# A change to a kernel

A Trainium2 kernel in raw Bass. Each change is traced through the code before it is run; then its result is given, and at the end why.

## The inputs

From the reference program:

~~~python
kernel_name = 'mk_seq_preln_d1_jaxref_r4_71f852'
_drawn_inputs = setup_inputs
def setup_inputs(seed: int=0):
    np.random.seed(seed)
    _w = jnp.asarray
    def _L0_attn_setup():
        import jax, jax.numpy as jnp
        import numpy as np
        D_MODEL = 256
        N_HEADS = 16
        D_K = D_MODEL // N_HEADS
        SEQ = 1024
        BATCH = 2
        LOCAL_WINDOW = 128
        SCALE = 1.0 / float(np.sqrt(D_K))
        INIT = 1.0 / float(np.sqrt(D_MODEL))
        def _local_mask(seq_len: int) -> jnp.ndarray:
            i = jnp.arange(seq_len)[:, None]
            j = jnp.arange(seq_len)[None, :]
            return (j <= i) & (j >= i - LOCAL_WINDOW)
        key = jax.random.key(seed)
        ks = jax.random.split(key, 9)
        mk = lambda k: jax.random.normal(k, (D_MODEL, D_MODEL), dtype=jnp.float32) * INIT
        return {'x': jax.random.normal(ks[0], (BATCH, SEQ, D_MODEL), dtype=jnp.float32), 'Wq': mk(ks[1]), 'bq': jnp.zeros((D_MODEL,), jnp.float32), 'Wk': mk(ks[2]), 'bk': jnp.zeros((D_MODEL,), jnp.float32), 'Wv': mk(ks[3]), 'bv': jnp.zeros((D_MODEL,), jnp.float32), 'Wo': mk(ks[4]), 'bo': jnp.zeros((D_MODEL,), jnp.float32)}
    _L0_attn_in = _L0_attn_setup()
    def _L0_ffn_setup():
        import jax, jax.numpy as jnp
        import numpy as np
        key = jax.random.key(seed)
        kx, kw = jax.random.split(key)
        x = jax.random.normal(kx, (32, 1024, 256), dtype=jnp.float32)
        weight = jax.random.normal(kw, (256, 256), dtype=jnp.float32) * 0.01
        return {'x': x, 'weight': weight}
    _L0_ffn_in = _L0_ffn_setup()
    _d = {'L0_attn_x': _L0_attn_in['x'], 'L0_attn_Wq': _L0_attn_in['Wq'], 'L0_attn_bq': _L0_attn_in['bq'], 'L0_attn_Wk': _L0_attn_in['Wk'], 'L0_attn_bk': _L0_attn_in['bk'], 'L0_attn_Wv': _L0_attn_in['Wv'], 'L0_attn_bv': _L0_attn_in['bv'], 'L0_attn_Wo': _L0_attn_in['Wo'], 'L0_attn_bo': _L0_attn_in['bo'], 'L0_ffn_weight': _L0_ffn_in['weight']}
    _x0 = _d['L0_attn_x']
    _d['L0_attn_x'] = jax.random.normal(jax.random.fold_in(jax.random.key(seed), 1), (8, 1024, 256), dtype=_x0.dtype)
    del _x0
    return _d
def setup_inputs(seed=0):
    import zlib
    import numpy as np
    out = dict(_drawn_inputs(seed))
    spreads = {'L0_attn_bq': (0.0, 0.539),
     'L0_attn_bk': (0.0, 0.8),
     'L0_attn_bv': (0.0, 0.1),
     'L0_attn_bo': (0.0, 0.1)}
    factors = {}
    for name, (base, spread) in spreads.items():
        noise = np.random.default_rng([zlib.crc32(name.encode()), seed]).standard_normal(out[name].shape)
        drawn = base * np.exp(spread * noise) if base else spread * noise
        out[name] = jnp.asarray(drawn.astype(out[name].dtype))
    for name, factor in factors.items():
        out[name] = (out[name] * factor).astype(out[name].dtype)
    return out
~~~

## The kernel

This version passes the check below. Parts that the changes do not touch are left out, as marked.

~~~python
from contextlib import ExitStack
import concourse.bass as bass
from concourse import mybir
F32 = mybir.dt.float32
F32R = mybir.dt.float32r
BF16 = mybir.dt.bfloat16
ACT = mybir.ActivationFunctionType
ALU = mybir.AluOpType
AX = mybir.AxisListType
P = 128
H = 16
DK = 16
D = H * DK
C = D // P
HB = H // C
TILES = 8
PAIRS = TILES // 2
ROWS = TILES * P
QB = 32
WIN = QB + P
SCALE = 0.25
EPS = 1e-5
SPREAD = 1e-9
MASKED = -1e30
SUMS = 3 * DK + 1
SC_FILLS = 8
MX_GROUPS = ((0, 1, 2), (3, 4, 5), (6, 7))
MXG = len(MX_GROUPS)
PV_GROUPS = ((0,), (1,), (2, 3))
def build(nc, x, wq_t, wk_t, wv_t, wo_t, wf_t, bq_c, bk_c, bv_c, bo_r, out):
    BATCHES = x.shape[0]
    LAST = BATCHES - 1
    NT = BATCHES * TILES
# ... lines 34 to 36 left out
    with ExitStack() as ctx:
        def sb(name, shape, dt=F32):
            return ctx.enter_context(nc.sbuf_tensor(name, shape, dt))
        def bank(name):
            return ctx.enter_context(nc.psum_tensor(name, [P, 512], F32))
        def sem(name):
            return ctx.enter_context(nc.semaphore(name))
        w_hi = {n: sb(f"wh_{n}", [P, C, D], F32R) for n in "qkvo"}
        w_lo = {n: sb(f"wl_{n}", [P, C, D], F32R) for n in "qkvo"}
        w_sign = sb("w_sign", [P, C, D], F32R)
        bq = sb("bq", [P, C])
        bk = sb("bk", [P, C])
        bv = sb("bv", [P, C])
        bvs = sb("bvs", [P, C])
        bo = sb("bo", [P, D])
        ident = sb("ident", [P, P])
        ident16 = sb("ident16", [P, P], BF16)
        ones = sb("ones", [P, P])
        edges = sb("edges", [P, 2, QB], BF16)
        window0 = sb("window0", [P, P // QB, WIN], BF16)
        half = sb("half", [P, 2])
# ... lines 58 to 72 left out
        q_stack = sb("q_stack", [P, HB, ROWS], F32R)
        k_stack = sb("k_stack", [P, H, 4 * P], F32R)
        k_max = sb("k_max", [P, HB, P + ROWS], BF16)
        v_ones = sb("v_ones", [P, TILES, H, 2 * DK])
        vsum = sb("vsum", [P, D])
# ... lines 78 to 100 left out
        def banks(name):
            return ctx.enter_context(nc.psum_tensor(name, [P, 2, 512], F32))
        sc_banks = banks("sc")
        sc_bank = [sc_banks[:, 0, :], sc_banks[:, 1, :]]
        mx_banks = banks("mx")
        pv_bank = bank("pv")
        ga = bank("ga")
        gb = bank("gb")
        gc = bank("gc")
        w_loaded = {n: sem(f"w_loaded_{n}") for n in "qkvof"}
        b_loaded = sem("b_loaded")
# ... lines 112 to 119 left out
        memset_done = sem("memset_done")
        q_zeroed, k_zeroed = sem("q_zeroed"), sem("k_zeroed")
        ones_done = sem("ones_done")
        ones_stacked = sem("ones_stacked")
        windows_done = sem("windows_done")
        pool_setup = sem("pool_setup")
        w_hi_done = sem("w_hi_done")
        w_lo_done = sem("w_lo_done")
# ... lines 128 to 130 left out
        nm1_done, nmr1_done = sem("nm1_done"), sem("nmr1_done")
# ... lines 132 to 134 left out
        v_filled, v_done, vsum_step = map(sem, ("v_filled", "v_done", "vsum_step"))
# ... lines 136 to 149 left out
        def wait(eng, s, n):
            if n > 0:
                eng.wait_ge(s, n)
        def halves(t):
            return t % 2, t // 2
        def parts(b, t):
            def tile(shift):
                bb, tt = b + (t + shift) // TILES, (t + shift) % TILES
                if not 0 <= bb <= LAST:
                    return None
                return bb, tt
            def pair(shift):
                n = t + shift
                if n % 2:
                    return None
                bb, pp = b + n // TILES, n // 2 % PAIRS
                if not 0 <= bb <= LAST:
                    return None
                return bb, pp
# ... lines 169 to 174 left out
        def run(eng, slot):
            for b in range(BATCHES):
                for t in range(TILES):
                    slot(b, t)
            for t in range(4):
                slot(BATCHES, t)
        block = ctx.enter_context(nc.Block())
        @block.sync
        def _(sp):
            def load_x(b, p):
                i, n = halves(p)
                wait(sp, xn_done, PAIRS * b + p - 1)
                sp.dma_start(xs[:, i], x_pair[b, p]).then_inc(x_loaded[i], 16)
            def stack_q(b, p, c):
                i, _ = halves(p)
                cols = slice(2 * P * p, 2 * P * (p + 1))
                g = PAIRS * b + p
                wait(sp, sc_filled, SC_FILLS * (TILES * (b - 1) + 2 * p + 2))
                if g == 0:
                    sp.wait_ge(q_zeroed, 1)
                sp.wait_ge(q_hi_done, g + 1)
                sp.wait_ge(q_lo_done, g + 1)
                for r, src in enumerate((q_hi, q_hi, q_lo)):
                    at = 64 * c + DK * r
                    sp.dma_start(q_stack[at:at + DK, :, cols].bitcast(F32),
                                 src[:, c, :].bitcast(F32)).then_inc(q_stacked[i], 16)
            def set_k_max(b, p):
                i, _ = halves(p)
                g = PAIRS * b + p
                wait(sp, mx_filled, MXG * (TILES * (b - 1) + min(2 * p + 3, TILES)))
                sp.wait_ge(k_16_done, g + 1)
                for c in range(C):
                    sp.dma_start(k_max[64 * c:64 * c + DK, :, P + 2 * P * p:P + 2 * P * (p + 1)],
                                 k_16[:, c, :]).then_inc(k_max_set[i], 16)
            def stack_k(b, p):
                i, _ = halves(p)
                g = PAIRS * b + p
                cols = slice(2 * P * (g % 2), 2 * P * (g % 2 + 1))
                wait(sp, sc_filled, SC_FILLS * (2 * g - 2))
                if g == 0:
                    sp.wait_ge(k_zeroed, 1)
                sp.wait_ge(k_hi_done, g + 1)
                sp.wait_ge(k_lo_done, g + 1)
                for c in range(C):
                    for r, src in enumerate((k_hi, k_lo, k_hi)):
                        at = 64 * c + DK * r
                        sp.dma_start(k_stack[at:at + DK, HB * c:HB * (c + 1), cols].bitcast(F32),
                                     src[:, g % 2, c, :].bitcast(F32)).then_inc(k_stacked[i], 16)
            def stack_nmax(b, t):
                i, _ = halves(t)
                sp.wait_ge(nm_done, TILES * b + t + 1)
                at = 3 * DK
                sp.dma_start(q_stack[at:at + 65:64, :, P * t:P * (t + 1)].bitcast(F32),
                             nmax_t[:, i, :].bitcast(F32)).then_inc(nmax_stacked[i], 16)
            def load_xr(b, t):
                i, _ = halves(t)
                wait(sp, x2_done, TILES * b + t - 1)
                sp.dma_start(xr[:, i], x_tile[b, t]).then_inc(xr_loaded[i], 16)
            def slot(b, t):
                now, part = parts(b, t)
# ... lines 235 to 247 left out
                if part["ff"]:
                    bb, tt = part["ff"]
                    i, _ = halves(tt)
                    sp.wait_ge(y_done, TILES * bb + tt + 1)
                    sp.dma_start(y_tile[bb, tt], x2[:, i]).then_inc(y_stored[i], 16)
            load_x(0, 0)
            load_x(0, 1)
            load_x(0, 2)
            for c in range(C):
                stack_q(0, 0, c)
            set_k_max(0, 0)
            sp.wait_ge(ones_done, 1)
            sp.wait_ge(k_zeroed, 1)
            for c in range(C):
                at = 64 * c + 3 * DK
                sp.dma_start(k_stack[at:at + 1, HB * c:HB * (c + 1), :].bitcast(F32),
                             ones[0:HB * 4, :]).then_inc(ones_stacked, 16)
            load_x(0, 3)
            for c in range(C):
                stack_q(0, 1, c)
            set_k_max(0, 1)
            stack_k(0, 0)
            stack_nmax(0, 0)
            stack_nmax(0, 1)
            run(sp, slot)
            for i in range(2):
                sp.wait_ge(y_stored[i], 16 * (NT // 2))
        @block.gpsimd
        def _(pool):
            g = nc.gpsimd
            g.memset(half[:, :], -0.5)
            g.memset(ident[:, :], 0.0).then_inc(pool_setup, 1)
            pool.wait_ge(pool_setup, 1)
            g.affine_select(out=ident[:, :], in_=ident[:, :], compare_op=ALU.not_equal, fill=1.0, base=0,
                            pattern=[[1, P]], channel_multiplier=-1).then_inc(pool_setup, 1)
            pool.wait_ge(pool_setup, 2)
            g.tensor_copy(ident16[:, :], ident[:, :]).then_inc(consts_done, 1)
            g.memset(edges[:, :, :], 0.0)
            g.memset(window0[:, :, :], 0.0).then_inc(pool_setup, 1)
            g.memset(k_max[:, :, 0:P], 0.0).then_inc(memset_done, 1)
            g.memset(k_stack[:, :, :].bitcast(F32), 0.0).then_inc(k_zeroed, 1)
            def make_windows():
                for rg in range(C):
                    rows = slice(64 * rg, 64 * rg + QB)
                    pool.wait_ge(pool_setup, 3)
                    g.affine_select(out=edges[rows, 0, :], in_=edges[rows, 0, :], compare_op=ALU.is_ge, fill=MASKED,
                                    base=0, pattern=[[1, QB]], channel_multiplier=-1).then_inc(windows_done, 1)
                    g.affine_select(out=edges[rows, 1, :], in_=edges[rows, 1, :], compare_op=ALU.is_ge, fill=MASKED,
                                    base=0, pattern=[[-1, QB]], channel_multiplier=1).then_inc(windows_done, 1)
                    m = window0[rows, :, :]
                    for k, (base, cm, step, per) in enumerate(((0, -1, 1, 0), (P, 1, -1, 0), (-P, 0, 1, QB))):
                        pool.wait_ge(pool_setup, 3 + 2 * rg + k)
                        g.affine_select(out=m, in_=m, compare_op=ALU.is_ge, fill=MASKED, base=base,
                                        pattern=[[per, P // QB], [step, WIN]],
                                        channel_multiplier=cm).then_inc(pool_setup if k < 2 else windows_done, 1)
                pool.wait_ge(windows_done, 6)
            def rsqrt1(b, p):
                n = PAIRS * b + p
                pool.wait_ge(mv1_done, n + 1)
                g.tensor_scalar(ve1[:, :], mv1[:, :, 1], EPS, None, ALU.add).then_inc(ve1_done, 1)
                pool.wait_ge(ve1_done, n + 1)
                g.tensor_tensor(rs1[:, :], ve1[:, :], half[:, :], ALU.pow).then_inc(rs1_done, 1)
                g.tensor_scalar(nm1[:, :], mv1[:, :, 0], -1.0, None, ALU.mult).then_inc(nm1_done, 1)
                pool.wait_ge(rs1_done, n + 1)
                pool.wait_ge(nm1_done, n + 1)
                g.tensor_tensor(nmr1[:, :], nm1[:, :], rs1[:, :], ALU.mult).then_inc(nmr1_done, 1)
            def sum_v(b, p):
                pool.wait_ge(v_done, PAIRS * b + p + 1)
                for j in range(2):
                    n = TILES * b + 2 * p + j
                    v = v_ones[:, 2 * p + j, :, 0:DK]
                    s = vsum[:, :].rearrange("p (h d) -> p h d", h=H)
                    if p == 0 and j == 0:
                        wait(pool, cb_filled, b)
                        g.tensor_copy(s, v).then_inc(vsum_step, 1)
                    else:
                        pool.wait_ge(vsum_step, n)
                        g.tensor_tensor(s, s, v, ALU.add).then_inc(vsum_step, 1)
            def mask_probs(b, t, r):
                n = TILES * b + t
                pool.wait_ge(exp_done, SC_FILLS * n + 4 * (r + 1))
                if t < TILES - 1:
                    nxt = prob[:, 2 + n % 3, HB * r:HB * (r + 1), :]
                    g.affine_select(out=nxt, in_=nxt, compare_op=ALU.is_ge, fill=0.0, base=0,
                                    pattern=[[0, HB], [-1, P]], channel_multiplier=1)
                own = prob[:, n % 2, HB * r:HB * (r + 1), :]
                g.affine_select(out=own, in_=own, compare_op=ALU.is_ge, fill=0.0, base=0,
                                pattern=[[0, HB], [1, P]], channel_multiplier=-1).then_inc(prob_masked, 1)
            def add_biases(b, t):
                i, n = halves(t)
                pool.wait_ge(brow_done, b + 1)
                pool.wait_ge(xr_loaded[i], 16 * (TILES // 2 * b + n + 1))
                g.tensor_tensor(xr[:, i], xr[:, i], brow[:, :], ALU.add).then_inc(xb_done, 1)
            def rsqrt2(b, t):
                n = TILES * b + t
                pool.wait_ge(mv2_done, n + 1)
                g.tensor_scalar(ve2[:, :], mv2[:, 1:2], EPS, None, ALU.add).then_inc(ve2_done, 1)
                pool.wait_ge(ve2_done, n + 1)
                g.tensor_tensor(rs2[:, t % 2:t % 2 + 1], ve2[:, :], half[:, 0:1], ALU.pow).then_inc(rs2_done, 1)
            def slot(b, t):
# ... lines 348 to 360 left out
                if part["op"]:
                    rsqrt2(*part["op"])
            rsqrt1(0, 0)
            rsqrt1(0, 1)
            make_windows()
            rsqrt1(0, 2)
            sum_v(0, 0)
            sum_v(0, 1)
            run(pool, slot)
        @block.scalar
        def _(act):
            a = nc.scalar
            for n, w in zip("qvkof", (wq_t, wv_t, wk_t, wo_t, wf_t)):
                act.dma_start(w_raw[n], w.rearrange("(c p) n -> p c n", p=P)).then_inc(w_loaded[n], 16)
                if n == "q":
                    for dst, src in ((bq, bq_c), (bk, bk_c), (bv, bv_c), (bo, bo_r)):
                        act.dma_start(dst[:, :], src).then_inc(b_loaded, 16)
            def w_part(n):
                act.wait_ge(w_loaded[n], 16)
                a.activation(w_hi[n][:, :, :], w_raw[n], ACT.Copy).then_inc(w_hi_done, 1)
            def norm1(b, p):
                i, _ = halves(p)
                n = PAIRS * b + p
                act.wait_ge(nmr1_done, n + 1)
                wait(act, t1_filled, n)
                for j in range(2):
                    last = a.activation(xn[:, j], xs[:, i, j], ACT.Identity, bias=nmr1[:, j:j + 1], scale=rs1[:, j:j + 1])
                last.then_inc(xn_done, 1)
            def xt_part(b, p, bank=gc):
                n = PAIRS * b + p
                act.wait_ge(t1_filled, n + 1)
                wait(act, k_filled, n)
                a.activation(xt_hi[:, :, :], bank[:, :].rearrange("p (c q) -> p c q", c=C), ACT.Copy).then_inc(xt_hi_done, 1)
            def q_part(b, p, bank=gc):
                g = PAIRS * b + p
                act.wait_ge(q_filled, g + 1)
                if g > 0:
                    act.wait_ge(q_stacked[(g - 1) % 2], 96 * ((g - 1) // 2 + 1))
                for c in range(C):
                    last = a.activation(q_hi[:, c, :], bank[:, 2 * P * c:2 * P * (c + 1)], ACT.Identity, bias=bq[:, c:c + 1])
                last.then_inc(q_hi_done, 1)
            def k_part(b, p, bank=gc):
                g = PAIRS * b + p
                act.wait_ge(k_filled, g + 1)
                if g > 1:
                    act.wait_ge(k_max_set[g % 2], 32 * (g // 2))
                    act.wait_ge(k_stacked[g % 2], 96 * (g // 2))
                for c in range(C):
                    last = a.activation(k_hi[:, g % 2, c, :], bank[:, 2 * P * c:2 * P * (c + 1)], ACT.Identity, bias=bk[:, c:c + 1])
                last.then_inc(k_hi_done, 1)
            def k_16_part(b, p):
                g = PAIRS * b + p
                act.wait_ge(k_hi_done, g + 1)
                if g > 0:
                    act.wait_ge(k_max_set[(g - 1) % 2], 32 * ((g - 1) // 2 + 1))
                a.activation(k_16[:, :, :], k_hi[:, g % 2, :, :].bitcast(F32), ACT.Copy).then_inc(k_16_done, 1)
            def v_part(b, p, bank=gc):
                n = PAIRS * b + p
                act.wait_ge(v_filled, n + 1)
                wait(act, pv_filled, TILES * (b - 1) + min(2 * p + 3, TILES))
                wait(act, vsum_step, TILES * b)
                a.activation(v_ones[:, 2 * p:2 * p + 2, :, 0:DK],
                             bank[:, :].rearrange("p (t h d) -> p t h d", t=2, h=H), ACT.Copy).then_inc(v_done, 1)
# ... lines 424 to 437 left out
            def nmax_part(b, t):
                i, m = halves(t)
                n = TILES * b + t
                act.wait_ge(nm_filled, n + 1)
                wait(act, nmax_stacked[i], 16 * (TILES // 2 * b + m))
                a.activation(nmax_t[:, i, :], gb[0:H, 0:P], ACT.Copy).then_inc(nm_done, 1)
            def slot(b, t):
# ... lines 445 to 467 left out
                if part["op"]:
# ... lines 469 to 471 left out
                    wait(act, op_filled, n)
                    a.activation(ct_hi[:, :, :], gb[:, 0:D].rearrange("p (c q) -> p c q", c=C), ACT.Copy).then_inc(ct_hi_done, 1)
                if now:
                    exp(b, t, 5)
# ... lines 476 to 481 left out
                if part["pv"]:
# ... lines 483 to 485 left out
                    wait(act, ut_filled, n - 1)
                    a.activation(u[:, tt % 2, :], pv_bank[:, :], ACT.Copy).then_inc(u_done, 1)
                if now:
                    exp(b, t, 7)
                if part["tqv"]:
                    v_part(*part["tqv"])
            w_part("q")
            for p in range(2):
                norm1(0, p)
            xt_part(0, 0, sc_bank[0])
            for n in "vko":
                w_part(n)
            act.wait_ge(b_loaded, 64)
            for p in range(2):
                if p > 0:
                    xt_part(0, p, sc_bank[p % 2])
                q_part(0, p)
                v_part(0, p, ga)
                k_part(0, p, gb)
                k_16_part(0, p)
            norm1(0, 2)
            xt_part(0, 2, pv_bank)
            nmax_part(0, 0)
            nmax_part(0, 1)
            q_part(0, 2)
            v_part(0, 2, ga)
            run(act, slot)
        @block.vector
        def _(dve):
            v = nc.vector
            v.memset(ones[:, :], 1.0).then_inc(ones_done, 1)
            v.memset(q_stack[:, :, :].bitcast(F32), 0.0).then_inc(q_zeroed, 1)
            v.memset(v_ones[:, :, :, DK:], 1.0).then_inc(memset_done, 1)
            def stats1(b, p):
                i, m = halves(p)
                n = PAIRS * b + p
                dve.wait_ge(x_loaded[i], 16 * (PAIRS // 2 * b + m + 1))
                wait(dve, mv1_done, n)
                for j in range(2):
                    last = v.bn_stats(st1[:, j], xs[:, i, j])
                last.then_inc(bn1_done, 1)
                dve.wait_ge(bn1_done, n + 1)
                wait(dve, xn_done, n)
                for j in range(2):
                    last = v.bn_aggr(mv1[:, j], st1[:, j])
                last.then_inc(mv1_done, 1)
            def xt_part(b, p, bank=gc):
                n = PAIRS * b + p
                dve.wait_ge(xt_hi_done, n + 1)
                v.tensor_tensor(xt_lo[:, :, :], bank[:, :].rearrange("p (c q) -> p c q", c=C),
                                xt_hi[:, :, :].bitcast(F32), ALU.subtract).then_inc(xt_lo_done, 1)
            def q_part(b, p, bank=gc):
                g = PAIRS * b + p
                dve.wait_ge(q_hi_done, g + 1)
                for c in range(C):
                    last = v.scalar_tensor_tensor(q_lo[:, c, :], bank[:, 2 * P * c:2 * P * (c + 1)], bq[:, c:c + 1],
                                                  q_hi[:, c, :].bitcast(F32), ALU.add, ALU.subtract)
                last.then_inc(q_lo_done, 1)
            def k_part(b, p, bank=gc):
                g = PAIRS * b + p
                dve.wait_ge(k_hi_done, g + 1)
                for c in range(C):
                    last = v.scalar_tensor_tensor(k_lo[:, g % 2, c, :], bank[:, 2 * P * c:2 * P * (c + 1)], bk[:, c:c + 1],
                                                  k_hi[:, g % 2, c, :].bitcast(F32), ALU.add, ALU.subtract)
                last.then_inc(k_lo_done, 1)
            def row_max(b, t, i, banks=mx_banks):
                n = TILES * b + t
                h0, m = MX_GROUPS[i][0], len(MX_GROUPS[i])
                dve.wait_ge(mx_filled, MXG * n + i + 1)
                if i == 0:
                    wait(dve, nm_filled, n - 1)
                v.tensor_reduce(nmax[:, n % 2, :].rearrange("p (r h) -> p r h", r=C)[:, :, h0:h0 + m],
                                banks[:, :, 0:WIN * m].rearrange("p r (h k) -> p r h k", k=WIN),
                                AX.X, ALU.max, negate=True).then_inc(mx_done, 1)
            def normalise(b, t):
                n = TILES * b + t
                dve.wait_ge(ut_filled, n + 1)
                ut = ga[:, :].rearrange("p (h e) -> p h e", h=H)
                v.reciprocal(rden[:, :], ut[:, :, DK]).then_inc(rden_done, 1)
                dve.wait_ge(rden_done, n + 1)
                wait(dve, ct_filled, n)
                v.tensor_tensor(cx[:, :, :], ut[:, :, 0:DK], rden[:, :].unsqueeze(2).broadcast_to([P, H, DK]),
                                ALU.mult).then_inc(cx_done, 1)
            def spread_bias(b):
                dve.wait_ge(cb_filled, b + 1)
                wait(dve, xb_done, TILES * b)
                for c in range(C):
                    last = v.tensor_scalar(cb[:, c, :], gc[:, P * c:P * (c + 1)], SPREAD, bvs[:, c:c + 1], ALU.mult, ALU.add)
                last.then_inc(cb_step, 1)
                dve.wait_ge(cb_step, 3 * b + 1)
                wait(dve, br_filled, b)
                v.tensor_copy(cb_hi[:, :, :], cb).then_inc(cb_step, 1)
                dve.wait_ge(cb_step, 3 * b + 2)
                v.tensor_tensor(cb_lo[:, :, :], cb, cb_hi[:, :, :].bitcast(F32), ALU.subtract).then_inc(cb_step, 1)
            def bias_row(b):
                dve.wait_ge(br_filled, b + 1)
                v.tensor_tensor(brow[:, :], ga[:, 0:D], bo[:, :], ALU.add).then_inc(brow_done, 1)
            def slot(b, t):
# ... lines 584 to 620 left out
                if part["op"]:
# ... lines 622 to 626 left out
                    dve.wait_ge(xb_done, n + 1)
                    v.tensor_tensor(x2[:, i], ga[:, 0:D], xr[:, i], ALU.add).then_inc(x2_done, 1)
                if now and t == 2:
                    spread_bias(b)
# ... lines 631 to 637 left out
                if now and (b, t) == (0, 0):
                    centre_signs()
            def split_w(i, n):
                dve.wait_ge(w_hi_done, i + 1)
                v.tensor_tensor(w_lo[n][:, :, :], w_raw[n], w_hi[n][:, :, :].bitcast(F32),
                                ALU.subtract).then_inc(w_lo_done, 1)
            def centre_signs():
                dve.wait_ge(sign_filled, 1)
                for c in range(C):
                    last = v.scalar_tensor_tensor(w_sign[:, c, :], ga[:, 0:D], -1.0 / D, w_sign[:, c, :].bitcast(F32),
                                                  ALU.mult, ALU.add)
                last.then_inc(w_sign_done, 1)
            for p in range(2):
                stats1(0, p)
            split_w(0, "q")
            xt_part(0, 0, sc_bank[0])
            for i, n in enumerate("vk"):
                split_w(i + 1, n)
            q_part(0, 0)
            stats1(0, 2)
            k_part(0, 0, gb)
            split_w(3, "o")
            xt_part(0, 1, sc_bank[1])
            q_part(0, 1)
            dve.wait_ge(b_loaded, 64)
            v.scalar_tensor_tensor(bvs[:, :], bv[:, :], ROWS * SPREAD, bv[:, :], ALU.mult, ALU.add).then_inc(bvs_done, 1)
            dve.wait_ge(w_loaded["f"], 16)
            v.tensor_scalar(w_pos, w_raw["f"], 0.0, None, ALU.is_gt)
            v.tensor_scalar(w_neg, w_raw["f"], 0.0, None, ALU.is_lt).then_inc(w_sign_done, 1)
            k_part(0, 1, gb)
            dve.wait_ge(w_sign_done, 1)
            v.tensor_tensor(w_sign[:, :, :], w_pos, w_neg, ALU.subtract).then_inc(w_sign_done, 1)
            for t in range(3):
                for i in range(MXG):
                    row_max(0, t, i, (mx_banks, sc_banks)[(MXG * t + i) % 2])
                if t == 0:
                    xt_part(0, 2, pv_bank)
                if t == 1:
                    q_part(0, 2)
            dve.wait_ge(bvs_done, 1)
            run(dve, slot)
        @block.tensor
        def _(pe):
            mm = nc.tensor.matmul
            def products(dst, terms):
                terms = [(l(c), r(c)) for l, r in terms for c in range(C)]
                for j, (l, r) in enumerate(terms):
                    last = mm(dst, l, r, start=j == 0, stop=j == len(terms) - 1)
                return last
            def t1(b, p, bank=gc):
                n = PAIRS * b + p
                pe.wait_ge(xn_done, n + 1)
                if bank is gc:
                    if p == 0:
                        pe.wait_ge(cb_step, 3 * b - 2)
                    else:
                        pe.wait_ge(k_lo_done, n)
                for c in range(C):
                    for j in range(2):
                        last = nc.tensor.transpose(bank[:, 2 * P * c + P * j:2 * P * c + P * (j + 1)],
                                                   xn[:, j, P * c:P * (c + 1)], ident[:, :])
                last.then_inc(t1_filled, 1)
            def qk(m, w, filled, bank):
                cols = slice(P * m, P * (m + 1))
                last = products(bank[:, 2 * P * m:2 * P * (m + 1)],
                                [(lambda c: w_hi[w][:, c, cols], lambda c: xt_hi[:, c, :]),
                                 (lambda c: w_hi[w][:, c, cols], lambda c: xt_lo[:, c, :]),
                                 (lambda c: w_lo[w][:, c, cols], lambda c: xt_hi[:, c, :])])
                if m == C - 1:
                    last.then_inc(filled, 1)
            def q_proj(b, p, m):
                if m == 0:
                    pe.wait_ge(xt_lo_done, PAIRS * b + p + 1)
                    if b == 0 and p < 3:
                        wait(pe, q_lo_done, p)
                qk(m, "q", q_filled, gc)
# ... lines 714 to 726 left out
            def k_proj(b, p, m, bank=gc):
                n = PAIRS * b + p
                if m == 0 and bank is gc:
                    pe.wait_ge(v_done, n + 1)
                elif m == 0:
                    wait(pe, k_lo_done, n)
                qk(m, "k", k_filled, bank)
# ... lines 734 to 764 left out
            def turn_max(b, t):
                n = TILES * b + t
                pe.wait_ge(mx_done, MXG * (n + 1))
                wait(pe, ct_lo_done, n - 5)
                wait(pe, nm_done, n)
                nc.tensor.transpose(gb[0:H, 0:P], nmax[:, n % 2, :], ident[:, :]).then_inc(nm_filled, 1)
            def scores(b, t, f):
                n = TILES * b + t
                if f == 0:
                    for tt in ((0, 1) if t == 0 else (t + 1,) if t < TILES - 1 else ()):
                        i, m = halves(tt)
                        pe.wait_ge(nmax_stacked[i], 16 * (TILES // 2 * b + m + 1))
                        if tt % 2 == 0:
                            i, m = halves(tt // 2)
                            pe.wait_ge(q_stacked[i], 96 * (PAIRS // 2 * b + m + 1))
                    if t % 2 == 0:
                        i, m = halves(t // 2)
                        pe.wait_ge(k_stacked[i], 96 * (PAIRS // 2 * b + m + 1))
                wait(pe, exp_done, SC_FILLS * n + f - 1)
                q = 2 * P if t < TILES - 1 else P
                ak = 2 * P * ((n // 2) % 2) + P * (t % 2)
                for j in range(2):
# ... lines 787 to 806 left out
            def turn_u(b, t):
                n = TILES * b + t
                pe.wait_ge(u_done, n + 1)
                wait(pe, x2_done, n)
                for cg in range(4):
                    last = nc.tensor.transpose(ga[:, P * cg:P * (cg + 1)], u[:, t % 2, P * cg:P * (cg + 1)], ident[:, :])
                last.then_inc(ut_filled, 1)
            def turn_c(b, t):
                n = TILES * b + t
                pe.wait_ge(cx_done, n + 1)
                wait(pe, t2_lo_done, n)
                if n == 0:
                    pe.wait_ge(nm_done, 6)
                flat = cx[:, :, :].rearrange("p h d -> p (h d)")
                for c in range(C):
                    last = nc.tensor.transpose(gb[:, P * c:P * (c + 1)], flat[:, P * c:P * (c + 1)], ident[:, :])
                last.then_inc(ct_filled, 1)
            def o_proj(dst, hi, lo):
                return products(dst, [(lambda c: hi[:, c, :], lambda c: w_hi["o"][:, c, :]),
                                      (lambda c: hi[:, c, :], lambda c: w_lo["o"][:, c, :]),
                                      (lambda c: lo[:, c, :], lambda c: w_hi["o"][:, c, :])])
            def turn_x2(b, t, later):
                n = TILES * b + t
                pe.wait_ge(x2_done, n + 1)
                if later:
                    pe.wait_ge(nm_done, n + 7)
                else:
                    pe.wait_ge(ct_lo_done, n + 1)
                for c in range(C):
                    last = nc.tensor.transpose(gb[:, P * c:P * (c + 1)], x2[:, t % 2, P * c:P * (c + 1)], ident[:, :])
                last.then_inc(t2_filled, 1)
            def second_layer(b, t, later):
                n = TILES * b + t
                pe.wait_ge(t2_lo_done, n + 1)
                if n == 0:
                    pe.wait_ge(w_sign_done, 3)
                if later:
                    pe.wait_ge(cx_done, n + 2)
                else:
                    pe.wait_ge(x2_done, n + 1)
                products(ga[:, 0:D], [(lambda c: t2_hi[:, c, :], lambda c: w_sign[:, c, :]),
                                      (lambda c: t2_lo[:, c, :], lambda c: w_sign[:, c, :])]).then_inc(ff_filled, 1)
            def sum_signs():
                pe.wait_ge(v_done, 3)
                for c in range(C):
                    last = mm(ga[:, 0:D], ones[:, :], w_sign[:, c, :].bitcast(F32), start=c == 0, stop=c == C - 1)
                last.then_inc(sign_filled, 1)
            def sum_bias(b):
                pe.wait_ge(vsum_step, TILES * (b + 1))
                pe.wait_ge(k_lo_done, PAIRS * (b + 1))
                for c in range(C):
                    last = mm(gc[:, P * c:P * (c + 1)], vsum[:, P * c:P * (c + 1)], ones[:, :], start=True, stop=True)
                last.then_inc(cb_filled, 1)
            def bias_proj(b):
                pe.wait_ge(cb_step, 3 * (b + 1))
                pe.wait_ge(cx_done, TILES * b + 1)
                o_proj(ga[:, 0:D], cb_hi, cb_lo).then_inc(br_filled, 1)
            def out_proj(b, t):
                n = TILES * b + t
                pe.wait_ge(ct_lo_done, n + 1)
                wait(pe, y_done, n)
                o_proj(ga[:, 0:D], ct_hi, ct_lo).then_inc(op_filled, 1)
            def slot(b, t):
                now, part = parts(b, t)
# ... lines 871 to 931 left out
                if tqv:
                    v_proj(*tqv, 1)
            def both(proj, b, p, *bank):
                for m in range(2):
                    proj(b, p, m, *bank)
            pe.wait_ge(consts_done, 1)
            for p in range(2):
                t1(0, p, sc_bank[p])
            for p in range(2):
                if p == 0:
                    pe.wait_ge(w_lo_done, 1)
                both(q_proj, 0, p)
                if p == 0:
                    pe.wait_ge(w_lo_done, 2)
                both(v_proj, 0, p, ga)
                if p == 0:
                    pe.wait_ge(w_lo_done, 3)
                both(k_proj, 0, p, gb)
            t1(0, 2, pv_bank)
            pe.wait_ge(memset_done, 2)
            pe.wait_ge(windows_done, 6)
            for t in range(3):
                for i in range(MXG):
                    max_scores(0, t, i, (mx_banks, sc_banks))
                if t == 0:
                    pe.wait_ge(k_lo_done, 2)
                if t < 2:
                    turn_max(0, t)
                if t == 1:
                    both(q_proj, 0, 2)
                    both(v_proj, 0, 2, ga)
            pe.wait_ge(q_lo_done, 3)
            pe.wait_ge(w_lo_done, 4)
            pe.wait_ge(w_sign_done, 2)
            pe.wait_ge(ones_stacked, 32)
            pe.wait_ge(mx_done, MXG * 3 - 1)
            run(pe, slot)
def kernel(L0_attn_x, L0_attn_Wq, L0_attn_bq, L0_attn_Wk, L0_attn_bk, L0_attn_Wv, L0_attn_bv, L0_attn_Wo,
           L0_attn_bo, L0_ffn_weight):
    import numpy as np
    import concourse.bacc as bacc
    from concourse.bass_utils import run_bass_kernel_spmd
    def by_place(w):
        w = np.asarray(w)
        return w.reshape(C, HB, DK, -1).transpose(0, 2, 1, 3).reshape(D, -1)
    def columns(v):
        return np.ascontiguousarray(np.asarray(v).reshape(C, P).T)
    arrays = {
        "x": np.asarray(L0_attn_x),
        "wq_t": by_place(L0_attn_Wq).T,
        "wk_t": by_place(L0_attn_Wk).T,
        "wv_t": np.asarray(L0_attn_Wv).T,
        "wo_t": np.asarray(L0_attn_Wo).T,
        "wf_t": np.asarray(L0_ffn_weight).T,
        "bq_c": columns(by_place(L0_attn_bq)),
        "bk_c": columns(by_place(L0_attn_bk)),
        "bv_c": columns(L0_attn_bv),
        "bo_r": np.broadcast_to(np.asarray(L0_attn_bo), (P, D)),
    }
    arrays = {k: np.ascontiguousarray(v) for k, v in arrays.items()}
    nc = bacc.Bacc("TRN2", target_bir_lowering=False, num_devices=1, dynamic_dma_scratch_size=2048)
    args = {k: nc.dram_tensor(k, v.shape, mybir.dt.from_np(v.dtype), kind="ExternalInput").ap() for k, v in arrays.items()}
    out = nc.dram_tensor("out", arrays["x"].shape, F32, kind="ExternalOutput").ap()
    build(nc, out=out, **args)
    result = run_bass_kernel_spmd(nc, [arrays], core_ids=[0])
    return result.results[0]["out"]
~~~

## The check

Each version is built for the chip and then run in the instruction-level simulator with its race detector on. The run must end, and the outputs must be finite and agree with the reference within bounds. A version can fail by a data race, a semaphore race, a deadlock, NaN or inf, wrong values, a read of memory that it has not written, or a refusal by the build. The simulator fills memory that was never written with NaN and refuses most reads of bytes that still belong to an earlier tile. The race detector takes semaphore waits and drains, with what follows from them, as order. Queue order serves between TensorE's matmuls and transposes, except in the row-tile case below; on another engine it does not order a compute instruction's write after an earlier compute instruction's read, whatever the distance. It also counts as data races, when nothing orders them, two engines on one PSUM bank and 32-partition quadrant, reads included; two matmuls from different row tiles of one tiling mode into one bank and quadrant; and two Pool instructions in which different Q7 cores both read or both write the same 16 partitions, the cores being counted from each operand's start partition. A wait on an engine's compute instruction covers its earlier compute instructions. Most reads of SBUF or PSUM bytes last written under another tensor's name are refused, padding included.

## Change 1, to the kernel above

~~~diff
--- before.py
+++ after.py
@@ -51,7 +51,7 @@
         bo = sb("bo", [P, D])
         ident = sb("ident", [P, P])
         ident16 = sb("ident16", [P, P], BF16)
-        ones = sb("ones", [P, P])
+        ones = sb("ones", [P, 2 * P])
         edges = sb("edges", [P, 2, QB], BF16)
         window0 = sb("window0", [P, P // QB, WIN], BF16)
         half = sb("half", [P, 2])
@@ -190,8 +190,8 @@
                 cols = slice(2 * P * p, 2 * P * (p + 1))
                 g = PAIRS * b + p
                 wait(sp, sc_filled, SC_FILLS * (TILES * (b - 1) + 2 * p + 2))
-                if g == 0:
-                    sp.wait_ge(q_zeroed, 1)
+                if g < PAIRS:
+                    sp.wait_ge(q_zeroed, 1 if g == 0 else 2)
                 sp.wait_ge(q_hi_done, g + 1)
                 sp.wait_ge(q_lo_done, g + 1)
                 for r, src in enumerate((q_hi, q_hi, q_lo)):
@@ -211,8 +211,8 @@
                 g = PAIRS * b + p
                 cols = slice(2 * P * (g % 2), 2 * P * (g % 2 + 1))
                 wait(sp, sc_filled, SC_FILLS * (2 * g - 2))
-                if g == 0:
-                    sp.wait_ge(k_zeroed, 1)
+                if g < 2:
+                    sp.wait_ge(k_zeroed, g + 1)
                 sp.wait_ge(k_hi_done, g + 1)
                 sp.wait_ge(k_lo_done, g + 1)
                 for c in range(C):
@@ -250,25 +250,30 @@
                     i, _ = halves(tt)
                     sp.wait_ge(y_done, TILES * bb + tt + 1)
                     sp.dma_start(y_tile[bb, tt], x2[:, i]).then_inc(y_stored[i], 16)
+            def stack_ones(i):
+                sp.wait_ge(k_zeroed, i + 1)
+                for c in range(C):
+                    at = 64 * c + 3 * DK
+                    sp.dma_start(k_stack[at:at + 1, HB * c:HB * (c + 1), 2 * P * i:2 * P * (i + 1)].bitcast(F32),
+                                 ones[0:HB, :]).then_inc(ones_stacked, 16)
             load_x(0, 0)
             load_x(0, 1)
-            load_x(0, 2)
+            for dst, src in ((bq, bq_c), (bk, bk_c), (bv, bv_c), (bo, bo_r)):
+                sp.dma_start(dst[:, :], src).then_inc(b_loaded, 16)
             for c in range(C):
                 stack_q(0, 0, c)
             set_k_max(0, 0)
-            sp.wait_ge(ones_done, 1)
-            sp.wait_ge(k_zeroed, 1)
-            for c in range(C):
-                at = 64 * c + 3 * DK
-                sp.dma_start(k_stack[at:at + 1, HB * c:HB * (c + 1), :].bitcast(F32),
-                             ones[0:HB * 4, :]).then_inc(ones_stacked, 16)
-            load_x(0, 3)
+            load_x(0, 2)
             for c in range(C):
                 stack_q(0, 1, c)
             set_k_max(0, 1)
+            sp.wait_ge(ones_done, 1)
+            stack_ones(0)
             stack_k(0, 0)
             stack_nmax(0, 0)
             stack_nmax(0, 1)
+            load_x(0, 3)
+            stack_ones(1)
             run(sp, slot)
             for i in range(2):
                 sp.wait_ge(y_stored[i], 16 * (NT // 2))
@@ -282,25 +287,25 @@
                             pattern=[[1, P]], channel_multiplier=-1).then_inc(pool_setup, 1)
             pool.wait_ge(pool_setup, 2)
             g.tensor_copy(ident16[:, :], ident[:, :]).then_inc(consts_done, 1)
+            g.memset(q_stack[:, :, 0:2 * P].bitcast(F32), 0.0).then_inc(q_zeroed, 1)
             g.memset(edges[:, :, :], 0.0)
             g.memset(window0[:, :, :], 0.0).then_inc(pool_setup, 1)
             g.memset(k_max[:, :, 0:P], 0.0).then_inc(memset_done, 1)
-            g.memset(k_stack[:, :, :].bitcast(F32), 0.0).then_inc(k_zeroed, 1)
-            def make_windows():
-                for rg in range(C):
-                    rows = slice(64 * rg, 64 * rg + QB)
-                    pool.wait_ge(pool_setup, 3)
-                    g.affine_select(out=edges[rows, 0, :], in_=edges[rows, 0, :], compare_op=ALU.is_ge, fill=MASKED,
-                                    base=0, pattern=[[1, QB]], channel_multiplier=-1).then_inc(windows_done, 1)
-                    g.affine_select(out=edges[rows, 1, :], in_=edges[rows, 1, :], compare_op=ALU.is_ge, fill=MASKED,
-                                    base=0, pattern=[[-1, QB]], channel_multiplier=1).then_inc(windows_done, 1)
-                    m = window0[rows, :, :]
-                    for k, (base, cm, step, per) in enumerate(((0, -1, 1, 0), (P, 1, -1, 0), (-P, 0, 1, QB))):
-                        pool.wait_ge(pool_setup, 3 + 2 * rg + k)
-                        g.affine_select(out=m, in_=m, compare_op=ALU.is_ge, fill=MASKED, base=base,
-                                        pattern=[[per, P // QB], [step, WIN]],
-                                        channel_multiplier=cm).then_inc(pool_setup if k < 2 else windows_done, 1)
-                pool.wait_ge(windows_done, 6)
+            def make_windows(rg):
+                rows = slice(64 * rg, 64 * rg + QB)
+                pool.wait_ge(pool_setup, 3)
+                pool.wait_ge(nmr1_done, rg + 1)
+                g.affine_select(out=edges[rows, 0, :], in_=edges[rows, 0, :], compare_op=ALU.is_ge, fill=MASKED,
+                                base=0, pattern=[[1, QB]], channel_multiplier=-1).then_inc(windows_done, 1)
+                g.affine_select(out=edges[rows, 1, :], in_=edges[rows, 1, :], compare_op=ALU.is_ge, fill=MASKED,
+                                base=0, pattern=[[-1, QB]], channel_multiplier=1).then_inc(windows_done, 1)
+                m = window0[rows, :, :]
+                for k, (base, cm, step, per) in enumerate(((0, -1, 1, 0), (P, 1, -1, 0), (-P, 0, 1, QB))):
+                    pool.wait_ge(pool_setup, 3 + 2 * rg + k)
+                    g.affine_select(out=m, in_=m, compare_op=ALU.is_ge, fill=MASKED, base=base,
+                                    pattern=[[per, P // QB], [step, WIN]],
+                                    channel_multiplier=cm).then_inc(pool_setup if k < 2 else windows_done, 1)
+                pool.wait_ge(windows_done, 3 * rg + 3)
             def rsqrt1(b, p):
                 n = PAIRS * b + p
                 pool.wait_ge(mv1_done, n + 1)
@@ -361,20 +366,21 @@
                 if part["op"]:
                     rsqrt2(*part["op"])
             rsqrt1(0, 0)
+            make_windows(0)
             rsqrt1(0, 1)
-            make_windows()
+            make_windows(1)
+            g.memset(q_stack[:, :, 2 * P:].bitcast(F32), 0.0).then_inc(q_zeroed, 1)
+            g.memset(k_stack[:, :, 0:2 * P].bitcast(F32), 0.0).then_inc(k_zeroed, 1)
             rsqrt1(0, 2)
             sum_v(0, 0)
+            g.memset(k_stack[:, :, 2 * P:].bitcast(F32), 0.0).then_inc(k_zeroed, 1)
             sum_v(0, 1)
             run(pool, slot)
         @block.scalar
         def _(act):
             a = nc.scalar
-            for n, w in zip("qvkof", (wq_t, wv_t, wk_t, wo_t, wf_t)):
+            for n, w in zip("qkvof", (wq_t, wk_t, wv_t, wo_t, wf_t)):
                 act.dma_start(w_raw[n], w.rearrange("(c p) n -> p c n", p=P)).then_inc(w_loaded[n], 16)
-                if n == "q":
-                    for dst, src in ((bq, bq_c), (bk, bk_c), (bv, bv_c), (bo, bo_r)):
-                        act.dma_start(dst[:, :], src).then_inc(b_loaded, 16)
             def w_part(n):
                 act.wait_ge(w_loaded[n], 16)
                 a.activation(w_hi[n][:, :, :], w_raw[n], ACT.Copy).then_inc(w_hi_done, 1)
@@ -390,6 +396,8 @@
                 n = PAIRS * b + p
                 act.wait_ge(t1_filled, n + 1)
                 wait(act, k_filled, n)
+                if b == 0:
+                    wait(act, v_filled, p)
                 a.activation(xt_hi[:, :, :], bank[:, :].rearrange("p (c q) -> p c q", c=C), ACT.Copy).then_inc(xt_hi_done, 1)
             def q_part(b, p, bank=gc):
                 g = PAIRS * b + p
@@ -490,23 +498,26 @@
                 if part["tqv"]:
                     v_part(*part["tqv"])
             w_part("q")
-            for p in range(2):
-                norm1(0, p)
+            norm1(0, 0)
             xt_part(0, 0, sc_bank[0])
-            for n in "vko":
-                w_part(n)
+            w_part("k")
+            w_part("v")
             act.wait_ge(b_loaded, 64)
-            for p in range(2):
-                if p > 0:
-                    xt_part(0, p, sc_bank[p % 2])
-                q_part(0, p)
-                v_part(0, p, ga)
-                k_part(0, p, gb)
-                k_16_part(0, p)
+            q_part(0, 0)
+            norm1(0, 1)
+            k_part(0, 0, gb)
+            k_16_part(0, 0)
+            xt_part(0, 1, sc_bank[1])
+            v_part(0, 0, ga)
+            w_part("o")
+            q_part(0, 1)
+            k_part(0, 1, gb)
+            k_16_part(0, 1)
+            nmax_part(0, 0)
+            v_part(0, 1, ga)
             norm1(0, 2)
+            nmax_part(0, 1)
             xt_part(0, 2, pv_bank)
-            nmax_part(0, 0)
-            nmax_part(0, 1)
             q_part(0, 2)
             v_part(0, 2, ga)
             run(act, slot)
@@ -514,8 +525,6 @@
         def _(dve):
             v = nc.vector
             v.memset(ones[:, :], 1.0).then_inc(ones_done, 1)
-            v.memset(q_stack[:, :, :].bitcast(F32), 0.0).then_inc(q_zeroed, 1)
-            v.memset(v_ones[:, :, :, DK:], 1.0).then_inc(memset_done, 1)
             def stats1(b, p):
                 i, m = halves(p)
                 n = PAIRS * b + p
@@ -647,17 +656,18 @@
                     last = v.scalar_tensor_tensor(w_sign[:, c, :], ga[:, 0:D], -1.0 / D, w_sign[:, c, :].bitcast(F32),
                                                   ALU.mult, ALU.add)
                 last.then_inc(w_sign_done, 1)
-            for p in range(2):
-                stats1(0, p)
+            stats1(0, 0)
             split_w(0, "q")
             xt_part(0, 0, sc_bank[0])
-            for i, n in enumerate("vk"):
-                split_w(i + 1, n)
+            stats1(0, 1)
+            split_w(1, "k")
+            v.memset(v_ones[:, :, :, DK:], 1.0).then_inc(memset_done, 1)
+            split_w(2, "v")
             q_part(0, 0)
+            k_part(0, 0, gb)
+            xt_part(0, 1, sc_bank[1])
+            split_w(3, "o")
             stats1(0, 2)
-            k_part(0, 0, gb)
-            split_w(3, "o")
-            xt_part(0, 1, sc_bank[1])
             q_part(0, 1)
             dve.wait_ge(b_loaded, 64)
             v.scalar_tensor_tensor(bvs[:, :], bv[:, :], ROWS * SPREAD, bv[:, :], ALU.mult, ALU.add).then_inc(bvs_done, 1)
@@ -670,10 +680,9 @@
             for t in range(3):
                 for i in range(MXG):
                     row_max(0, t, i, (mx_banks, sc_banks)[(MXG * t + i) % 2])
-                if t == 0:
+                if t == 1:
                     xt_part(0, 2, pv_bank)
-                if t == 1:
-                    q_part(0, 2)
+            q_part(0, 2)
             dve.wait_ge(bvs_done, 1)
             run(dve, slot)
         @block.tensor
@@ -780,6 +789,8 @@
                     if t % 2 == 0:
                         i, m = halves(t // 2)
                         pe.wait_ge(k_stacked[i], 96 * (PAIRS // 2 * b + m + 1))
+                if n in (0, 2) and f == 0:
+                    pe.wait_ge(ones_stacked, 32 if n == 0 else 64)
                 wait(pe, exp_done, SC_FILLS * n + f - 1)
                 q = 2 * P if t < TILES - 1 else P
                 ak = 2 * P * ((n // 2) % 2) + P * (t % 2)
@@ -849,13 +860,13 @@
             def sum_signs():
                 pe.wait_ge(v_done, 3)
                 for c in range(C):
-                    last = mm(ga[:, 0:D], ones[:, :], w_sign[:, c, :].bitcast(F32), start=c == 0, stop=c == C - 1)
+                    last = mm(ga[:, 0:D], ones[:, 0:P], w_sign[:, c, :].bitcast(F32), start=c == 0, stop=c == C - 1)
                 last.then_inc(sign_filled, 1)
             def sum_bias(b):
                 pe.wait_ge(vsum_step, TILES * (b + 1))
                 pe.wait_ge(k_lo_done, PAIRS * (b + 1))
                 for c in range(C):
-                    last = mm(gc[:, P * c:P * (c + 1)], vsum[:, P * c:P * (c + 1)], ones[:, :], start=True, stop=True)
+                    last = mm(gc[:, P * c:P * (c + 1)], vsum[:, P * c:P * (c + 1)], ones[:, 0:P], start=True, stop=True)
                 last.then_inc(cb_filled, 1)
             def bias_proj(b):
                 pe.wait_ge(cb_step, 3 * (b + 1))
@@ -935,19 +946,16 @@
                 for m in range(2):
                     proj(b, p, m, *bank)
             pe.wait_ge(consts_done, 1)
-            for p in range(2):
-                t1(0, p, sc_bank[p])
-            for p in range(2):
-                if p == 0:
-                    pe.wait_ge(w_lo_done, 1)
-                both(q_proj, 0, p)
-                if p == 0:
-                    pe.wait_ge(w_lo_done, 2)
-                both(v_proj, 0, p, ga)
-                if p == 0:
-                    pe.wait_ge(w_lo_done, 3)
-                both(k_proj, 0, p, gb)
-            t1(0, 2, pv_bank)
+            t1(0, 0, sc_bank[0])
+            pe.wait_ge(w_lo_done, 1)
+            both(q_proj, 0, 0)
+            pe.wait_ge(w_lo_done, 2)
+            both(k_proj, 0, 0, gb)
+            t1(0, 1, sc_bank[1])
+            pe.wait_ge(w_lo_done, 3)
+            both(v_proj, 0, 0, ga)
+            both(q_proj, 0, 1)
+            both(k_proj, 0, 1, gb)
             pe.wait_ge(memset_done, 2)
             pe.wait_ge(windows_done, 6)
             for t in range(3):
@@ -957,13 +965,15 @@
                     pe.wait_ge(k_lo_done, 2)
                 if t < 2:
                     turn_max(0, t)
+                if t == 0:
+                    both(v_proj, 0, 1, ga)
                 if t == 1:
-                    both(q_proj, 0, 2)
-                    both(v_proj, 0, 2, ga)
+                    t1(0, 2, pv_bank)
+            both(q_proj, 0, 2)
+            both(v_proj, 0, 2, ga)
             pe.wait_ge(q_lo_done, 3)
             pe.wait_ge(w_lo_done, 4)
             pe.wait_ge(w_sign_done, 2)
-            pe.wait_ge(ones_stacked, 32)
             pe.wait_ge(mx_done, MXG * 3 - 1)
             run(pe, slot)
 def kernel(L0_attn_x, L0_attn_Wq, L0_attn_bq, L0_attn_Wk, L0_attn_bk, L0_attn_Wv, L0_attn_bv, L0_attn_Wo,
~~~

### Trace

1. The hunks in order.
 - `ones` becomes [P, 2P].
 - `stack_q` waits `q_zeroed` 1 for g=0 and 2 for g=1..3.
 - `stack_k` waits `k_zeroed` g+1 for g<2.
 - SP: new `stack_ones(i)` for half i of `k_stack`; the bias loads move here; `load_x(0,2)` and `load_x(0,3)` come later.
 - Pool: `q_stack` and `k_stack` are zeroed in halves; `make_windows(rg)` is split with an `nmr1_done` wait.
 - Act: weight order q,k,v,o,f; `xt_part` waits `v_filled` p for b=0; the prologue is reordered.
 - DVE: the `q_stack` memset goes; the prologue is reordered.
 - PE: `scores` waits `ones_stacked` 32 at n=0 and 64 at n=2; `ones[:, 0:P]`; the prologue is reordered; the wait before `run` is removed.

2. Shapes. `ones[0:HB, :]` is 8×256 = 2048 elements. The destination, one partition × 8 heads × 256 columns, is also 2048. `ones` grows by 512 bytes per partition. Both matmuls now take 128 columns, as before. SP waits `ones_done` 1 before the first `stack_ones`, so the source is written.

3. Are Pool's halves zeroed before DMAs land in them? `stack_q(0,0)` writes columns 0:256 after `q_zeroed` 1, and `stack_q(0,1)` writes 256:512 after 2. `stack_nmax` follows both on SP, so every later column is covered. `stack_k(0,0)` needs `k_zeroed` 1, `stack_k(0,1)` needs 2, and `stack_ones(i)` needs i+1. All the zeroing increments come from Pool, in its own order. This closes.

4. Pool cores. Window instructions for rg=1 start at partition 64, so cores 0 and 1 touch partitions that cores 4 and 5 serve in full-height instructions. `pool.wait_ge(nmr1_done, 2)` covers everything earlier on Pool, and `pool.wait_ge(windows_done, 6)` holds the following memset. For rg=0 the mapping is the native one. Inside rg=1, `pool_setup` goes 5, 6, 7 and the k-th wait is 5+k. No overlap remains.

5. Weight order. Act increments `w_hi_done` for q,k,v,o as 1..4. DVE's `split_w(0,"q")`, `(1,"k")`, `(2,"v")`, `(3,"o")` match. PE waits `w_lo_done` 1 for q, 2 for k and 3 for v. The location of `w_raw` is left out.

6. Does an `xt` overwrite meet a late `v_proj`? `v_proj(0,0)` now follows `k_proj(0,0)`, so `k_filled` alone would not cover it. Act's new `wait(act, v_filled, p)` does: `xt_part(0,1)` needs 1 and `xt_part(0,2)` needs 2. DVE's `xt_lo` write follows through `xt_hi_done`.

7. Banks.
 - `gc`: `q_proj(0,1)` waits `q_lo_done` 1.
 - `gb`: `k_proj(0,1)` waits `k_lo_done` 1, and `turn_max(0,0)` comes after `k_lo_done` 2.
 - `ga`: `v_proj` is partly left out. However, `v_proj(0,1)` follows PE's `k_lo_done` 2, which rests on `k_hi_done` 2, and Act's `v_part(0,0)` stands before that `k_part`. `v_proj(0,2)` follows `xt_lo_done` 3, and Act's `v_part(0,1)` is before `xt_part(0,2)`.
 - The `sc` banks are free by `xt_lo_done` 2.

8. Is there a cycle?
 - DVE `stats1(0,1)` needs `xn_done` 1, from Act's `norm1(0,0)`. `norm1(0,1)` needs Pool's second `rsqrt1`, hence `mv1_done` 2, available by then.
 - DVE `stats1(0,2)` needs `load_x(0,2)`, behind `set_k_max(0,0)`, which needs `k_16_done` 1. Act gives that without DVE's later work.
 - `split_w(3,"o")` needs Act's `w_part("o")`, behind `v_filled` 1, which needs `w_lo_done` 3, already issued.
 - `stack_q(0,1)` needs `q_lo_done` 2, which DVE reaches after `stats1(0,2)`.
 - SP's `k_zeroed` 2 needs `sum_v(0,0)`, hence `v_done` 1.

 No cycle appears on the printed lines.

9. The semaphore `ones_stacked`. In the passing code it has two DMAs and one wait for their total of 32. Now four DMAs add 16 each: two in `stack_ones(0)` and two in `stack_ones(1)`. PE waits 32 at n=0, meaning the first two only. Must the first pair land, or that wait pass, before the second pair is issued? Between the calls SP waits `k_hi_done` 1, `k_lo_done` 1, `nm_done` 1 and 2, `xn_done` 2 and `k_zeroed` 2.

10. Each of these traced back: `nm_done` 2 comes from `nmax_part(0,1)`, behind `turn_max(0,1)` and `mx_done` 6. `k_zeroed` 2 comes from Pool after `sum_v(0,0)`. `xn_done` 2 comes from `norm1(0,1)`. None descends from `ones_stacked` or from `scores(0,0,0)`, its only printed waiter. Hence all four DMAs may be in flight together.

11. The Trainium skill's page "DMA: Bandwidth & Descriptors" says completion is not FIFO per issuing engine, that a semaphore collects separate increments from up to 16 engines, and that two in-flight DMAs sharing one can meet a threshold before the first has landed. So 32 can be reached with some increments from `stack_ones(1)` and a part of `stack_ones(0)` missing. Sharing the SP queue does not help.

12. Do the other shared counters have the same hole? `b_loaded` is waited for at its full 64. `x_loaded[0]` gets its second load only after `xn_done` 1. `nmax_stacked[0]` gets its second only after Act waited for 16. `q_stacked` alternates by pair, and a pair's Act write waits for the previous stack. Only `ones_stacked` is open. The wait for 64 at n=2 is the full total and is sound.

13. Weighing. Everything else traced closes. The open place is the partial wait of 32 on a semaphore that two unordered DMA groups raise. It holds on any schedule, because no dependency chain separates the groups, even if the values come out right. The forecast is a semaphore race report on `ones_stacked`.

Verdict before the run: it fails with a semaphore race (chance of passing: 7 in 100).

### Result

The version failed with a semaphore race.

~~~text
SemaphoreRace: PE (I-8069) waits for semaphore $125 ones_stacked >= 32, which can be met by SP (I-92) (incremented it to 16), SP (I-93) (incremented it to 32) and also by SP (I-110) (incremented it to 48), SP (I-111) (incremented it to 64): on hardware the wait may pass after either.
~~~

## Trying a fix

Steps 9 to 11 found it: PE's wait for `ones_stacked` >= 32 counts SP I-92 and I-93 but can be met with I-110 and I-111. Each half of `k_stack` needs its own semaphore, awaited at its full 32, so the first scores need not wait for half 1.

~~~diff
--- before.py
+++ after.py
@@ -121,5 +121,5 @@
         q_zeroed, k_zeroed = sem("q_zeroed"), sem("k_zeroed")
         ones_done = sem("ones_done")
-        ones_stacked = sem("ones_stacked")
+        ones_stacked = [sem(f"ones_stacked_{i}") for i in range(2)]
         windows_done = sem("windows_done")
         pool_setup = sem("pool_setup")
@@ -256,5 +256,5 @@
                     at = 64 * c + 3 * DK
                     sp.dma_start(k_stack[at:at + 1, HB * c:HB * (c + 1), 2 * P * i:2 * P * (i + 1)].bitcast(F32),
-                                 ones[0:HB, :]).then_inc(ones_stacked, 16)
+                                 ones[0:HB, :]).then_inc(ones_stacked[i], 16)
             load_x(0, 0)
             load_x(0, 1)
@@ -791,5 +791,5 @@
                         pe.wait_ge(k_stacked[i], 96 * (PAIRS // 2 * b + m + 1))
                 if n in (0, 2) and f == 0:
-                    pe.wait_ge(ones_stacked, 32 if n == 0 else 64)
+                    pe.wait_ge(ones_stacked[n // 2], 32)
                 wait(pe, exp_done, SC_FILLS * n + f - 1)
                 q = 2 * P if t < TILES - 1 else P
~~~

Each semaphore now gets exactly two increments of 16, and its wait at n=0 or n=2 asks for both, so no uncounted DMA can meet it. No wait is added and no order changes, so no new cycle arises. One more semaphore is used. The remaining risk is a fault that the first report hid, likely in the reordered prologue where some waits are left out. Chance of passing: 86 in 100.

The patched version passed the check.

The pass confirms that no semaphore race is left on `ones_stacked` and that the report hid no other fault the check finds; it was not run on a chip. The patch cures the fault: each half's wait counts only its own two DMAs. It adds no order and keeps the change whole, with the first scores still not waiting for half 1, at the price of one more semaphore.

## Why change 1 failed

The deciding rule is on the skill page "DMA: Bandwidth & Descriptors": DMAs from one issuing engine need not complete in order, and two in flight on one semaphore can fill a count before the earlier has landed. Before the change only two DMAs raised the semaphore, and 32 was their full total.

The trace in hindsight. The forecast was right. Steps 9 to 11 decided it, by setting four increments against a wait for two of them and finding no wait between the pairs that descends from the first.

Step 1's "zeroed in halves", taken up in step 3's question, fits `k_stack` only: `q_stack` has 1024 columns, and Pool zeroes 256 of them and then 768. The columns that step 3 names are right. Another slip is in step 10: `scores(0,0,0)` is not the "only printed waiter" of `ones_stacked`, since the scores at n=2 wait for 64. That wait comes later on PE, and none of SP's waits between the pairs descends from it, so the conclusion stands.

Step 12's "Only `ones_stacked` is open" was not shown for every semaphore; the patched version's pass settles it for the simulator. Steps 5, 7 and 10 rested partly on left-out lines (`w_raw`, `v_proj`, and `max_scores` behind `mx_done`); for step 10 the report bears the conclusion out.

To carry over. When a change splits DMAs on one semaphore into groups and waits for a partial total, check that something orders the later group's issue after the earlier group's landing or after that wait; otherwise add that order, wait for the full total, or give each group its own semaphore.
